# Panel 0 adjacency transposes: loading the second chunk pre-transposed and sharing the remaining turns between the vector and scalar engines

A Trainium2 kernel in raw Bass, reviewed for correctness before it was run.

## The reference

~~~python
import numpy as np
import jax
import jax.numpy as jnp
def _softmax(x, axis=-1):
    return jax.nn.softmax(x, axis=axis)
def _gelu(x):
    return jax.nn.gelu(x, approximate=True)
def _silu(x):
    return jax.nn.silu(x)
def _sigmoid(x):
    return jax.nn.sigmoid(x)
def _layernorm(x, axis=-1, eps=1e-05):
    m = jnp.mean(x, axis=axis, keepdims=True)
    v = jnp.var(x, axis=axis, keepdims=True)
    return (x - m) / jnp.sqrt(v + eps)
def _scatter_add(tgt, idx, src, axis=0):
    return tgt.at[idx].add(src)
def _segment_sum(src, seg, n):
    return jax.ops.segment_sum(src, seg, n)
kernel_name = 'mk_adj_preln_d1_adj_r2_351932'
def setup_inputs(seed: int=0):
    np.random.seed(seed)
    _w = jnp.asarray
    def _rec_inputs():
        import jax
        import jax.numpy as jnp
        _gk = jax.random.key(seed)
        x = 0.0001732 + 1 * jax.random.normal(jax.random.fold_in(_gk, 1), (5120, 64), jnp.float32)
        _w = (1.0 + jnp.arange(5120, dtype=jnp.float32)) ** (-0.5)
        _w = _w / _w.mean()
        _pij = jnp.clip(0.00078125 * _w[:, None] * _w[None, :], 0.0, 1.0)
        _a = jax.random.uniform(jax.random.fold_in(_gk, 2), (5120, 5120)) < _pij
        _af = _a.astype(jnp.float32)
        _af = _af * jax.random.uniform(jax.random.fold_in(_gk, 3), (5120, 5120), jnp.float32, 0.05, 0.02)
        adj = _af
        return (x, adj)
    x, adj = _rec_inputs()
    def _L0_gnn_setup():
        import jax, jax.numpy as jnp
        import numpy as np
        N_USERS = 2048
        N_ITEMS = 3072
        EMB = 64
        LN_EPS = 1e-05
        key = jax.random.key(seed)
        ks = jax.random.split(key, 10)
        N = N_USERS + N_ITEMS
        ego = jax.random.normal(ks[0], (N, EMB), jnp.float32)
        adj = (jax.random.uniform(ks[1], (N, N), jnp.float32) < 0.01).astype(jnp.float32) * 0.02
        xav = float(np.sqrt(6.0 / (EMB + EMB)))
        W_u = jax.random.uniform(ks[2], (EMB, EMB), jnp.float32, -xav, xav)
        W_i = jax.random.uniform(ks[3], (EMB, EMB), jnp.float32, -xav, xav)
        diag_u = jax.random.uniform(ks[4], (N_USERS,), jnp.float32, 0.99, 1.01)
        diag_i = jax.random.uniform(ks[5], (N_ITEMS,), jnp.float32, 0.99, 1.01)
        par_u = jax.random.uniform(ks[6], (2,), jnp.float32, 0.0, 0.99)
        par_i = jax.random.uniform(ks[7], (2,), jnp.float32, 0.0, 0.99)
        ln_gamma = jnp.ones((EMB,), jnp.float32)
        ln_beta = jnp.zeros((EMB,), jnp.float32)
        return {'ego_embeddings': ego, 'adj': adj, 'W_u': W_u, 'diag_u': diag_u, 'par_u': par_u, 'W_i': W_i, 'diag_i': diag_i, 'par_i': par_i, 'ln_gamma': ln_gamma, 'ln_beta': ln_beta}
    _L0_gnn_all = _L0_gnn_setup()
    _L0_gnn_in = {k: v for k, v in _L0_gnn_all.items() if k in ('W_u', 'diag_u', 'par_u', 'W_i', 'diag_i', 'par_i', 'ln_gamma', 'ln_beta')}
    del _L0_gnn_all
    return {'x': x, 'adj': adj, 'L0_gnn_W_u': _L0_gnn_in['W_u'], 'L0_gnn_diag_u': _L0_gnn_in['diag_u'], 'L0_gnn_par_u': _L0_gnn_in['par_u'], 'L0_gnn_W_i': _L0_gnn_in['W_i'], 'L0_gnn_diag_i': _L0_gnn_in['diag_i'], 'L0_gnn_par_i': _L0_gnn_in['par_i'], 'L0_gnn_ln_gamma': _L0_gnn_in['ln_gamma'], 'L0_gnn_ln_beta': _L0_gnn_in['ln_beta']}
def reference(x, adj, L0_gnn_W_u, L0_gnn_diag_u, L0_gnn_par_u, L0_gnn_W_i, L0_gnn_diag_i, L0_gnn_par_i, L0_gnn_ln_gamma, L0_gnn_ln_beta):
    import jax
    import jax.numpy as jnp
    def _L0_gnn_ref(ego_embeddings, adj, W_u, diag_u, par_u, W_i, diag_i, par_i, ln_gamma, ln_beta):
        import jax, jax.numpy as jnp
        import numpy as np
        N_USERS = 2048
        N_ITEMS = 3072
        EMB = 64
        LN_EPS = 1e-05
        nu = diag_u.shape[0]
        res = ego_embeddings
        ego_u = ego_embeddings[:nu]
        ego_i = ego_embeddings[nu:]
        u = par_u[0] * par_u[1] * (diag_u[:, None] * ego_u @ W_u) + ego_u
        i = par_i[0] * par_i[1] * (diag_i[:, None] * ego_i @ W_i) + ego_i
        e = jnp.concatenate([u, i], axis=0)
        h = adj @ (adj.T @ e)
        mu = jnp.mean(h, axis=-1, keepdims=True)
        var = jnp.var(h, axis=-1, keepdims=True)
        out = (h - mu) * jax.lax.rsqrt(var + LN_EPS) * ln_gamma + ln_beta + res
        return out
    h = jnp.maximum(_layernorm(x, axis=-1), 0.0)
    x = x + _L0_gnn_ref(h, adj, L0_gnn_W_u, L0_gnn_diag_u, L0_gnn_par_u, L0_gnn_W_i, L0_gnn_diag_i, L0_gnn_par_i, L0_gnn_ln_gamma, L0_gnn_ln_beta)
    return x
_drawn_inputs = setup_inputs
def setup_inputs(seed=0):
    import zlib
    import numpy as np
    out = dict(_drawn_inputs(seed))
    spreads = {'L0_gnn_ln_gamma': (1.0, 0.2), 'L0_gnn_ln_beta': (0.0, 0.1)}
    factors = {'L0_gnn_diag_u': 8.0, 'L0_gnn_W_i': 2.924, 'L0_gnn_diag_i': 8.0}
    for name, (base, spread) in spreads.items():
        noise = np.random.default_rng([zlib.crc32(name.encode()), seed]).standard_normal(out[name].shape)
        drawn = base * np.exp(spread * noise) if base else spread * noise
        out[name] = jnp.asarray(drawn.astype(out[name].dtype))
    for name, factor in factors.items():
        out[name] = (out[name] * factor).astype(out[name].dtype)
    return out
~~~

## The kernel before

This version passed the check below.

~~~python
from contextlib import ExitStack
import concourse.bass as bass
from concourse import mybir
P = 128
N = 5120
D = 64
N_USERS = 2048
CHUNK = 512
PANELS = N // CHUNK
BLOCKS = CHUNK // P
GROUPS = N // (2 * CHUNK)
GT = 2 * BLOCKS
TILES = N // P
USER_GROUPS = N_USERS // (2 * CHUNK)
TURNS = GROUPS * BLOCKS // 2
LAST = PANELS - 1
LAST_LOADED = (0, 1, 2, 3, 4)
LAST_TURNED = [m for m in range(GROUPS) if m not in LAST_LOADED]
LN_EPS = 1e-5
F32 = mybir.dt.float32
BF16 = mybir.dt.bfloat16
ALU = mybir.AluOpType
ACT = mybir.ActivationFunctionType
AX = mybir.AxisListType
def gnn_layer(nc, x, adj_rows, adj_cols, adj_last, w_u, w_i, diag, par_u, par_i, gamma, beta, out):
    ctx = ExitStack()
    with ctx:
        def sb(name, shape):
            return ctx.enter_context(nc.sbuf_tensor(name, shape, F32))
        def sem(name):
            return ctx.enter_context(nc.semaphore(name))
        turned = sb("turned", [P, 2, GROUPS, BLOCKS, CHUNK])
        direct = sb("direct", [P, GROUPS, BLOCKS, CHUNK])
        cols = sb("cols", [P, GROUPS, BLOCKS, CHUNK])
        xs = sb("xs", [P, TILES, D])
        e = sb("e", [P, TILES, D])
        ident = sb("ident", [P, P])
        centre = sb("centre", [P, P])
        wdiag = sb("wdiag", [P, 2, P])
        diag_s = sb("diag_s", [P, TILES])
        par = sb("par", [P, 2, 2])
        gamma_s = sb("gamma_s", [P, D])
        beta_s = sb("beta_s", [P, D])
        eps = sb("eps", [P, 1])
        centred = sb("centred", [P, 2, GT, D])
        squares = sb("squares", [P, 2, GT, D])
        scaled = sb("scaled", [P, 2, GT, D])
        mean = sb("mean", [P, 2, GT])
        var = sb("var", [P, 2, GT])
        rstd = sb("rstd", [P, 2, GT])
        across = sb("across", [P, 2, CHUNK])
        t_across = sb("t_across", [P, CHUNK])
        t = sb("t", [P, 2, BLOCKS, D])
        zeros = ctx.enter_context(nc.sbuf_tensor("zeros", [P, CHUNK], BF16))
        h_acc = ctx.enter_context(nc.psum_tensor("h_acc", [P, GROUPS, CHUNK], F32))
        t_acc = ctx.enter_context(nc.psum_tensor("t_acc", [P, CHUNK], F32))
        turn = ctx.enter_context(nc.psum_tensor("turn", [P, 2, CHUNK], F32))
        s_diag = sem("s_diag")
        s_vectors = sem("s_vectors")
        s_w = sem("s_w")
        s_turned = [[sem(f"s_turned{a}{m}") for m in range(GROUPS)] for a in range(2)]
        s_direct = [sem(f"s_direct{m}") for m in range(GROUPS)]
        s_cols = [sem(f"s_cols{m}") for m in range(GROUPS)]
        s_x = s_cols
        s_eps = sem("s_eps")
        s_zero = sem("s_zero")
        s_ident = sem("s_ident")
        s_centre_part = sem("s_centre_part")
        s_centre = sem("s_centre")
        s_sum = sem("s_sum")
        s_mean = sem("s_mean")
        s_centred = sem("s_centred")
        s_squares = sem("s_squares")
        s_var = sem("s_var")
        s_std = sem("s_std")
        s_rstd = sem("s_rstd")
        s_scale = sem("s_scale")
        s_h = sem("s_h")
        s_dh = sem("s_dh")
        s_dh_across = sem("s_dh_across")
        s_dh_copied = sem("s_dh_copied")
        s_dhw = sem("s_dhw")
        s_dhw_copied = sem("s_dhw_copied")
        s_dhw_back = sem("s_dhw_back")
        s_e = sem("s_e")
        s_res_part = sem("s_res_part")
        s_res = sem("s_res")
        s_first_done = sem("s_first_done")
        s_group_done = sem("s_group_done")
        s_turn_full = [sem(f"s_turn_full{b}") for b in range(2)]
        s_turn_kept = [sem(f"s_turn_kept{b}") for b in range(2)]
        s_t_across = sem("s_t_across")
        s_t_back = sem("s_t_back")
        s_t = sem("s_t")
        s_o_across = sem("s_o_across")
        s_o_centred = sem("s_o_centred")
        s_o_gamma = sem("s_o_gamma")
        s_o_scaled = sem("s_o_scaled")
        s_o_done = sem("s_o_done")
        s_out = sem("s_out")
        def middle_steps(eng, step):
            with eng.Fori(0, PANELS // 2 - 1) as i:
                step(2 * i + 1, 1, i)
                step(2 * i + 2, 0, i + 1)
        def turned_groups(g):
            return LAST_TURNED if isinstance(g, int) and g == LAST else list(range(GROUPS))
        def turns_before(g, m):
            return TURNS * (g + 1) + BLOCKS // 2 * turned_groups(g).index(m)
        def turns_before_0(m, chunk):
            return BLOCKS * m + BLOCKS // 2 * chunk
        def turned_loads(a, half):
            return half + 2 * a
        def rows_of(m):
            return slice(GT * m, GT * (m + 1))
        def by_tile(v, d=D):
            return v.unsqueeze(2).to_broadcast([P, GT, d])
        block = ctx.enter_context(nc.Block())
        @block.sync
        def _(sp):
            sp.dma_start(xs[:, 0:GT, :], x[:, 0:GT, :]).then_inc(s_x[0], 16)
            sp.dma_start(diag_s[:], diag).then_inc(s_diag, 16)
            for n, v in enumerate((par_u, par_i)):
                sp.dma_start(par[:, n, :], v.partition_broadcast(P)).then_inc(s_diag, 16)
            def load(where, what, signal):
                sp.dma_start(where.rearrange("p b c -> p (b c)"), what).then_inc(signal, 16)
            def load_cols(g, m):
                load(cols[:, m], adj_cols[g - 1, m], s_cols[m])
            def step(g, a):
                for m in range(GROUPS):
                    sp.wait_ge(s_group_done, GROUPS * (g - 1) + m + 1)
                    load(turned[:, a, m], adj_rows[g, m, 0], s_turned[a][m])
                    load(direct[:, m], adj_rows[g, m, 1], s_direct[m])
                    if not (isinstance(g, int) and g == 1):
                        load_cols(g - 1, m)
            for m in range(GROUPS):
                load(turned[:, 1, m], adj_rows[0, m, 0], s_turned[1][m])
                load(direct[:, m], adj_rows[0, m, 1], s_direct[m])
            step(1, 1)
            with sp.Fori(1, PANELS // 2) as i:
                step(2 * i, 0)
                step(2 * i + 1, 1)
            for m in range(GROUPS):
                sp.wait_ge(s_group_done, GROUPS * LAST + m + 1)
                if m in LAST_LOADED:
                    load(turned[:, 0, m], adj_last[LAST_LOADED.index(m)], s_turned[0][m])
                load_cols(LAST, m)
            for m in range(GROUPS):
                sp.wait_ge(s_o_done, m + 1)
                sp.dma_start(out[:, rows_of(m), :], xs[:, rows_of(m), :]).then_inc(s_out, 16)
            sp.wait_ge(s_out, 16 * GROUPS)
        @block.gpsimd
        def _(pool):
            nc.gpsimd.memset(eps[:], LN_EPS).then_inc(s_eps, 1)
            nc.gpsimd.memset(ident[:], 0.0).then_inc(s_zero, 1)
            nc.gpsimd.memset(wdiag[:], 0.0).then_inc(s_zero, 1)
            nc.gpsimd.memset(zeros[:], 0.0).then_inc(s_zero, 1)
            nc.gpsimd.memset(centre[:], 0.0).then_inc(s_zero, 1)
            pool.wait_ge(s_zero, 4)
            nc.gpsimd.affine_select(out=ident[:], in_=ident[:], compare_op=ALU.not_equal, fill=1.0, base=0,
                                    pattern=[[-1, P]], channel_multiplier=1).then_inc(s_ident, 1)
            for m in range(GROUPS):
                if m == 0:
                    pool.wait_ge(s_scale, 2)
                if m >= 2:
                    pool.wait_ge(s_dh_across, m - 1)
                pool.wait_ge(s_h, m + 1)
                nc.gpsimd.tensor_tensor(scaled[:, m % 2], e[:, rows_of(m), :], by_tile(diag_s[:, rows_of(m)]),
                                        ALU.mult).then_inc(s_dh, 1)
                nc.gpsimd.tensor_tensor(xs[:, rows_of(m), :], xs[:, rows_of(m), :], e[:, rows_of(m), :],
                                        ALU.add).then_inc(s_res_part, 1)
            pool.wait_ge(s_vectors, 32)
            for m in range(GROUPS):
                pool.wait_ge(s_res_part, m + 1)
                nc.gpsimd.tensor_tensor(xs[:, rows_of(m), :], xs[:, rows_of(m), :],
                                        beta_s[:].unsqueeze(1).to_broadcast([P, GT, D]),
                                        ALU.add).then_inc(s_res, 1)
            pool.wait_ge(s_res, GROUPS)
            for d in range(2):
                half = slice(D * d, D * (d + 1))
                nc.gpsimd.memset(centre[half, half], -1.0 / D).then_inc(s_centre_part, 1)
            pool.wait_ge(s_centre_part, 2)
            nc.gpsimd.affine_select(out=centre[:], in_=centre[:], compare_op=ALU.not_equal, fill=1.0 - 1.0 / D,
                                    base=0, pattern=[[-1, P]], channel_multiplier=1).then_inc(s_centre, 1)
        @block.scalar
        def _(act):
            for m in range(1, GROUPS):
                act.dma_start(xs[:, GT * m:GT * (m + 1), :], x[:, GT * m:GT * (m + 1), :]).then_inc(s_x[m], 16)
            act.wait_ge(s_zero, 4)
            for n, w in enumerate((w_u, w_i)):
                for d in range(2):
                    act.dma_start(wdiag[D * d:D * (d + 1), n, D * d:D * (d + 1)], w).then_inc(s_w, 16)
            act.dma_start(gamma_s[:], gamma.partition_broadcast(P)).then_inc(s_vectors, 16)
            act.dma_start(beta_s[:], beta.partition_broadcast(P)).then_inc(s_vectors, 16)
            def square(n):
                act.wait_ge(s_centred, n + 1)
                if n >= 2:
                    act.wait_ge(s_var, n - 1)
                nc.scalar.activation(squares[:, n % 2], centred[:, n % 2], ACT.Square).then_inc(s_squares, 1)
            def square_out(m):
                n = GROUPS + m
                act.wait_ge(s_o_centred, m + 1)
                act.wait_ge(s_var, n - 1)
                nc.scalar.activation(squares[:, n % 2], turn[:, m % 2].rearrange("p (k d) -> p k d", d=D),
                                     ACT.Square).then_inc(s_squares, 1)
            def std(n):
                act.wait_ge(s_var, n + 1)
                if n == 0:
                    act.wait_ge(s_eps, 1)
                nc.scalar.activation(var[:, n % 2], var[:, n % 2], ACT.Sqrt, bias=eps[:],
                                     scale=1.0 / D).then_inc(s_std, 1)
            def dh_across(m):
                act.wait_ge(s_dh_across, m + 1)
                if m >= 2:
                    act.wait_ge(s_dhw_back, m - 1)
                nc.scalar.copy(across[:, m % 2], h_acc[:, m]).then_inc(s_dh_copied, 1)
            def dhw_across(m):
                act.wait_ge(s_dhw, m + 1)
                nc.scalar.copy(across[:, m % 2], h_acc[:, m]).then_inc(s_dhw_copied, 1)
            def keep_turn(g, a, m, b):
                act.wait_ge(s_turn_full[b % 2], turns_before(g, m) + b // 2 + 1)
                nc.scalar.copy(turned[:, a, m, :, P * b:P * (b + 1)],
                               turn[:, b % 2].rearrange("p (k r) -> p k r", k=BLOCKS)
                               ).then_inc(s_turn_kept[b % 2], 1)
            def keep_t_across(g):
                act.wait_ge(s_first_done, g + 1)
                nc.scalar.copy(t_across[:], t_acc[:]).then_inc(s_t_across, 1)
            def step(g, a, half):
                for m in range(GROUPS):
                    if m == GROUPS - 1:
                        keep_t_across(g)
                    if m in turned_groups(g):
                        for b in range(1, BLOCKS, 2):
                            keep_turn(g, a, m, b)
            def keep_turn_0(m, chunk, blocks):
                for b in blocks:
                    act.wait_ge(s_turn_full[b % 2], turns_before_0(m, chunk) + b // 2 + 1)
                    where = (turned[:, 0, m, :, P * b:P * (b + 1)],
                             cols[:, m, b].rearrange("p (k r) -> p k r", k=BLOCKS))[chunk]
                    nc.scalar.copy(where, turn[:, b % 2].rearrange("p (k r) -> p k r", k=BLOCKS)
                                   ).then_inc(s_turn_kept[b % 2], 1)
            square(0)
            square(1)
            std(0)
            keep_turn_0(0, 0, range(2))
            dh_across(0)
            square(2)
            std(1)
            keep_turn_0(0, 0, range(2, BLOCKS))
            dhw_across(0)
            keep_turn_0(0, 1, range(BLOCKS))
            for m in range(GROUPS):
                if m + 3 < GROUPS:
                    square(m + 3)
                if m + 2 < GROUPS:
                    std(m + 2)
                if m + 1 < GROUPS:
                    dh_across(m + 1)
                    keep_turn_0(m + 1, 0, range(BLOCKS))
                    dhw_across(m + 1)
                    keep_turn_0(m + 1, 1, range(BLOCKS))
            keep_t_across(0)
            middle_steps(act, step)
            step(LAST, LAST % 2, LAST // 2)
            for m in range(GROUPS):
                act.wait_ge(s_group_done, GROUPS * PANELS + m + 1)
                if m >= 2:
                    act.wait_ge(s_o_centred, m - 1)
                nc.scalar.copy(across[:, m % 2], h_acc[:, m]).then_inc(s_o_across, 1)
                square_out(m)
                std(GROUPS + m)
        @block.vector
        def _(dve):
            def centre_rows(n, source):
                nc.vector.tensor_reduce(mean[:, n % 2], source, AX.X, ALU.add).then_inc(s_sum, 1)
                dve.wait_ge(s_sum, n + 1)
                nc.vector.tensor_scalar(mean[:, n % 2], mean[:, n % 2], 1.0 / D, None, ALU.mult).then_inc(s_mean, 1)
                dve.wait_ge(s_mean, n + 1)
                nc.vector.tensor_tensor(centred[:, n % 2], source, by_tile(mean[:, n % 2]),
                                        ALU.subtract).then_inc(s_centred, 1)
            def sum_squares(n):
                dve.wait_ge(s_squares, n + 1)
                nc.vector.tensor_reduce(var[:, n % 2], squares[:, n % 2], AX.X, ALU.add).then_inc(s_var, 1)
            def inverse_deviation(n):
                dve.wait_ge(s_std, n + 1)
                nc.vector.reciprocal(rstd[:, n % 2], var[:, n % 2]).then_inc(s_rstd, 1)
                dve.wait_ge(s_rstd, n + 1)
                return by_tile(rstd[:, n % 2])
            def centre_x(m):
                dve.wait_ge(s_x[m], 16)
                centre_rows(m, xs[:, rows_of(m), :])
            def layer_input(m):
                sum_squares(m)
                r = inverse_deviation(m)
                nc.vector.scalar_tensor_tensor(e[:, rows_of(m), :], centred[:, m % 2], 0.0, r,
                                               ALU.max, ALU.mult).then_inc(s_h, 1)
            def embed(m):
                dve.wait_ge(s_dhw_back, m + 1)
                dve.wait_ge(s_res_part, m + 1)
                nc.vector.tensor_tensor(e[:, rows_of(m), :], h_acc[:, m].rearrange("p (k d) -> p k d", d=D),
                                        e[:, rows_of(m), :], ALU.add).then_inc(s_e, 1)
            def keep_turn(g, a, m, b):
                dve.wait_ge(s_turn_full[0], turns_before(g, m) + b // 2 + 1)
                nc.vector.tensor_copy(turned[:, a, m, :, P * b:P * (b + 1)],
                                      turn[:, 0].rearrange("p (k r) -> p k r", k=BLOCKS)
                                      ).then_inc(s_turn_kept[0], 1)
            def keep_t(g, a):
                dve.wait_ge(s_t_back, g + 1)
                nc.vector.tensor_reduce(t[:, a], t_acc[:].rearrange("p (b s d) -> p b d s", b=BLOCKS, s=2),
                                        AX.X, ALU.add).then_inc(s_t, 1)
            def step(g, a, half):
                for m in range(GROUPS):
                    if m in turned_groups(g):
                        keep_turn(g, a, m, 0)
                    if m == GROUPS - 1:
                        keep_t(g, a)
                    if m in turned_groups(g):
                        keep_turn(g, a, m, 2)
            centre_x(0)
            dve.wait_ge(s_diag, 48)
            for n, (lo, hi) in enumerate(((0, N_USERS // P), (N_USERS // P, TILES))):
                nc.vector.tensor_scalar(diag_s[:, lo:hi], diag_s[:, lo:hi], par[:, n, 0:1], par[:, n, 1:2],
                                        ALU.mult, ALU.mult).then_inc(s_scale, 1)
            for m in range(1, GROUPS + 2):
                if m < GROUPS:
                    centre_x(m)
                if m <= GROUPS:
                    layer_input(m - 1)
                if m >= 2:
                    embed(m - 2)
            keep_t(0, 0)
            middle_steps(dve, step)
            step(LAST, LAST % 2, LAST // 2)
            gamma_rows = gamma_s[:].unsqueeze(1).to_broadcast([P, GT, D])
            for m in range(GROUPS):
                n = GROUPS + m
                sum_squares(n)
                if m == 0:
                    dve.wait_ge(s_vectors, 32)
                nc.vector.tensor_tensor(scaled[:, m % 2], turn[:, m % 2].rearrange("p (k d) -> p k d", d=D),
                                        gamma_rows, ALU.mult).then_inc(s_o_gamma, 1)
                r = inverse_deviation(n)
                dve.wait_ge(s_o_gamma, m + 1)
                nc.vector.tensor_tensor(scaled[:, m % 2], scaled[:, m % 2], r, ALU.mult).then_inc(s_o_scaled, 1)
                dve.wait_ge(s_o_scaled, m + 1)
                dve.wait_ge(s_res, m + 1)
                res = xs[:, rows_of(m), :].rearrange("p (s b) d -> p b s d", s=2)
                nc.vector.tensor_tensor(res, scaled[:, m % 2].rearrange("p (b s) d -> p b s d", s=2), res,
                                        ALU.add).then_inc(s_o_done, 1)
        @block.tensor
        def _(pe):
            def dh_turn(m):
                if m == 0:
                    pe.wait_ge(s_ident, 1)
                pe.wait_ge(s_dh, m + 1)
                for b in range(BLOCKS):
                    last = nc.tensor.transpose(h_acc[:, m, P * b:P * (b + 1)],
                                               scaled[:, m % 2, 2 * b:2 * b + 2, :].rearrange("p k d -> p (k d)"),
                                               ident[:])
                last.then_inc(s_dh_across, 1)
            def dh_weights(m):
                if m == 0:
                    pe.wait_ge(s_w, 64)
                pe.wait_ge(s_dh_copied, m + 1)
                nc.tensor.matmul(h_acc[:, m], wdiag[:, int(m >= USER_GROUPS)], across[:, m % 2],
                                 start=True, stop=True).then_inc(s_dhw, 1)
            def dhw_turn(m):
                pe.wait_ge(s_dhw_copied, m + 1)
                for b in range(BLOCKS):
                    last = nc.tensor.transpose(h_acc[:, m, P * b:P * (b + 1)],
                                               across[:, m % 2, P * b:P * (b + 1)], ident[:])
                last.then_inc(s_dhw_back, 1)
            def clear(m):
                pe.wait_ge(s_e, m + 1)
                nc.tensor.matmul(h_acc[:, m], zeros[:, 0:P], zeros[:], start=True, stop=False,
                                 skip_group_check=True)
            def first(g, buffer, loads, m):
                pe.wait_ge(s_turned[buffer][m], 16 * loads)
                pe.wait_ge(s_direct[m], 16 * (g + 1))
                for k in range(BLOCKS):
                    for s, rows in enumerate((turned[:, buffer, m, k], direct[:, m, k])):
                        last = nc.tensor.matmul(t_acc[D * s:D * (s + 1), :], e[:, GT * m + BLOCKS * s + k, :], rows,
                                                start=(m == 0 and k == 0),
                                                stop=(m == GROUPS - 1 and k == BLOCKS - 1))
                if m == GROUPS - 1:
                    last.then_inc(s_first_done, 1)
                return last
            def turn_block(rows, b):
                for k in range(BLOCKS):
                    last = nc.tensor.transpose(turn[:, b % 2, P * k:P * (k + 1)], rows[:, k, P * b:P * (b + 1)],
                                               ident[:])
                last.then_inc(s_turn_full[b % 2], 1)
            def turn_blocks(g, a, m, blocks):
                for b in blocks:
                    pe.wait_ge(s_turn_kept[b % 2], turns_before(g, m) + b // 2)
                    turn_block(turned[:, a, m], b)
            def turn_blocks_0(m, chunk, blocks):
                if 0 in blocks:
                    pe.wait_ge((s_turned[1][m], s_direct[m])[chunk], 16)
                for b in blocks:
                    before = turns_before_0(m, chunk) + b // 2
                    if before:
                        pe.wait_ge(s_turn_kept[b % 2], before)
                    turn_block((turned[:, 1, m], direct[:, m])[chunk], b)
            def second_waits(g, m):
                pe.wait_ge(s_cols[m], 16 * (g + 1))
                if m in turned_groups(g):
                    for b in range(2):
                        pe.wait_ge(s_turn_kept[b], turns_before(g, m) + 2)
                else:
                    pe.wait_ge(s_turned[0][m], 16 * (turned_loads(0, LAST // 2) + 1))
                if m == 0:
                    pe.wait_ge(s_t, g + 1)
            def second(g, a, m, blocks):
                for b in blocks:
                    if m in turned_groups(g):
                        chunk0 = turned[:, a, m, :, P * b:P * (b + 1)]
                    else:
                        chunk0 = turned[:, 0, m, b]
                    for s, rows in enumerate((chunk0, cols[:, m, b])):
                        last = nc.tensor.matmul(h_acc[D * s:D * (s + 1), m], t[:, a, b, :], rows, start=False,
                                                stop=(isinstance(g, int) and g == LAST and b == BLOCKS - 1),
                                                skip_group_check=True)
                return last
            def t_turn(g):
                pe.wait_ge(s_t_across, g + 1)
                for b in range(BLOCKS):
                    last = nc.tensor.transpose(t_acc[:, P * b:P * (b + 1)], t_across[:, P * b:P * (b + 1)], ident[:])
                    if isinstance(g, int) and g == 0 and b == 0:
                        last.then_inc(s_group_done, 1)
                last.then_inc(s_t_back, 1)
            def step(g, a, half):
                for m in range(GROUPS):
                    if m == 0:
                        pe.wait_ge(s_t, g)
                    first(g, a, turned_loads(a, half), m)
                    turns = m in turned_groups(g)
                    if turns:
                        turn_blocks(g, a, m, (0, 1))
                    second_waits(g - 1, m)
                    second(g - 1, 1 - a, m, (0, 1))
                    if m == GROUPS - 1:
                        t_turn(g)
                    if turns:
                        turn_blocks(g, a, m, (2, 3))
                    second(g - 1, 1 - a, m, (2, 3)).then_inc(s_group_done, 1)
            def out_turn(m):
                if m == 0:
                    pe.wait_ge(s_centre, 1)
                pe.wait_ge(s_o_across, m + 1)
                if m >= 2:
                    pe.wait_ge(s_squares, GROUPS + m - 1)
                    pe.wait_ge(s_o_gamma, m - 1)
                else:
                    pe.wait_ge(s_turn_kept[m], TURNS * PANELS + BLOCKS // 2 * len(LAST_TURNED))
                for b in range(BLOCKS):
                    last = nc.tensor.matmul(turn[:, m % 2, P * b:P * (b + 1)],
                                            across[:, m % 2, P * b:P * (b + 1)], centre[:], start=True, stop=True)
                last.then_inc(s_o_centred, 1)
            pe.wait_ge(s_ident, 1)
            turn_blocks_0(0, 0, range(2))
            dh_turn(0)
            turn_blocks_0(0, 0, range(2, BLOCKS))
            dh_weights(0)
            dhw_turn(0)
            turn_blocks_0(0, 1, range(BLOCKS))
            for m in range(GROUPS):
                clear(m)
                last = first(0, 1, 1, m)
                if m + 1 < GROUPS:
                    last.then_inc(s_group_done, 1)
                    dh_turn(m + 1)
                    turn_blocks_0(m + 1, 0, range(BLOCKS))
                    dh_weights(m + 1)
                    dhw_turn(m + 1)
                    turn_blocks_0(m + 1, 1, range(BLOCKS))
            t_turn(0)
            middle_steps(pe, step)
            step(LAST, LAST % 2, LAST // 2)
            for m in range(GROUPS):
                second_waits(LAST, m)
                second(LAST, LAST % 2, m, (0, 1))
                if m >= 1:
                    out_turn(m - 1)
                second(LAST, LAST % 2, m, (2, 3)).then_inc(s_group_done, 1)
            out_turn(GROUPS - 1)
def kernel(x, adj, L0_gnn_W_u, L0_gnn_diag_u, L0_gnn_par_u, L0_gnn_W_i, L0_gnn_diag_i, L0_gnn_par_i,
           L0_gnn_ln_gamma, L0_gnn_ln_beta):
    import concourse.bacc as bacc
    import numpy as np
    from concourse.bass_utils import run_bass_kernel_spmd
    def tiles(v):
        v = np.asarray(v)
        return np.ascontiguousarray(np.swapaxes(v.reshape(TILES, P, *v.shape[1:]), 0, 1))
    by_rows = np.asarray(adj).reshape(GROUPS, 2, BLOCKS, P, PANELS, CHUNK)
    by_cols = np.asarray(adj).reshape(GROUPS, 2, CHUNK, PANELS, BLOCKS, P)[:, 1, :, 1:]
    last_by_cols = np.asarray(adj).reshape(GROUPS, 2, CHUNK, PANELS, BLOCKS, P)[:, 0, :, LAST]
    arrays = {
        "x": tiles(x),
        "adj_rows": np.ascontiguousarray(by_rows.transpose(4, 0, 1, 3, 2, 5)).reshape(
            PANELS, GROUPS, 2, P, BLOCKS * CHUNK),
        "adj_cols": np.ascontiguousarray(by_cols.transpose(2, 0, 4, 3, 1)).reshape(
            PANELS - 1, GROUPS, P, BLOCKS * CHUNK),
        "adj_last": np.ascontiguousarray(last_by_cols[list(LAST_LOADED)].transpose(0, 3, 2, 1)).reshape(
            len(LAST_LOADED), P, BLOCKS * CHUNK),
        "w_u": np.asarray(L0_gnn_W_u),
        "w_i": np.asarray(L0_gnn_W_i),
        "diag": tiles(np.concatenate([np.asarray(L0_gnn_diag_u), np.asarray(L0_gnn_diag_i)])),
        "par_u": np.asarray(L0_gnn_par_u),
        "par_i": np.asarray(L0_gnn_par_i),
        "gamma": np.asarray(L0_gnn_ln_gamma),
        "beta": np.asarray(L0_gnn_ln_beta),
    }
    nc = bacc.Bacc("TRN2", target_bir_lowering=False, num_devices=1)
    ins = [nc.dram_tensor(name, a.shape, F32, kind="ExternalInput").ap() for name, a in arrays.items()]
    out = nc.dram_tensor("out", (P, TILES, D), F32, kind="ExternalOutput").ap()
    gnn_layer(nc, *ins, out)
    got = run_bass_kernel_spmd(nc, [arrays], core_ids=[0]).results[0]["out"]
    return np.ascontiguousarray(np.swapaxes(got, 0, 1)).reshape(N, D)
~~~

## The change

In panel 0 the kernel used to transpose both 512-row chunks of every group on the tensor engine, and the scalar engine copied all of the results out of PSUM. The change loads the second chunk's column form from HBM by default, by extending `adj_cols` to all ten panels, and keeps the on-chip turn only for groups listed in `FIRST_BOTH`, which is empty here. The remaining panel 0 turns are split as in later panels: the vector engine evacuates `turn[:, 0]` and the scalar engine evacuates `turn[:, 1]`. The turn and load counts are re-derived from `FIRST_BOTH`, so the split can be tuned.

~~~diff
--- before.py
+++ after.py
@@ -12,8 +12,9 @@
 GT = 2 * BLOCKS
 TILES = N // P
 USER_GROUPS = N_USERS // (2 * CHUNK)
 TURNS = GROUPS * BLOCKS // 2
+FIRST_BOTH = ()
 LAST = PANELS - 1
 LAST_LOADED = (0, 1, 2, 3, 4)
 LAST_TURNED = [m for m in range(GROUPS) if m not in LAST_LOADED]
 LN_EPS = 1e-5
@@ -104,13 +105,17 @@
                 step(2 * i + 2, 0, i + 1)
         def turned_groups(g):
             return LAST_TURNED if isinstance(g, int) and g == LAST else list(range(GROUPS))
         def turns_before(g, m):
-            return TURNS * (g + 1) + BLOCKS // 2 * turned_groups(g).index(m)
+            return TURNS * g + BLOCKS // 2 * (len(FIRST_BOTH) + turned_groups(g).index(m))
         def turns_before_0(m, chunk):
-            return BLOCKS * m + BLOCKS // 2 * chunk
+            return BLOCKS // 2 * (m + chunk + sum(n < m for n in FIRST_BOTH))
+        def cols_loads(g, m):
+            return g + 1 + (m not in FIRST_BOTH)
         def turned_loads(a, half):
             return half + 2 * a
+        def turned_into_0(m, chunk, b):
+            return (turned[:, 0, m, :, P * b:P * (b + 1)], cols[:, m, b].rearrange("p (k r) -> p k r", k=BLOCKS))[chunk]
         def rows_of(m):
             return slice(GT * m, GT * (m + 1))
         def by_tile(v, d=D):
             return v.unsqueeze(2).to_broadcast([P, GT, d])
@@ -123,15 +128,15 @@
                 sp.dma_start(par[:, n, :], v.partition_broadcast(P)).then_inc(s_diag, 16)
             def load(where, what, signal):
                 sp.dma_start(where.rearrange("p b c -> p (b c)"), what).then_inc(signal, 16)
             def load_cols(g, m):
-                load(cols[:, m], adj_cols[g - 1, m], s_cols[m])
+                load(cols[:, m], adj_cols[g, m], s_cols[m])
             def step(g, a):
                 for m in range(GROUPS):
                     sp.wait_ge(s_group_done, GROUPS * (g - 1) + m + 1)
                     load(turned[:, a, m], adj_rows[g, m, 0], s_turned[a][m])
                     load(direct[:, m], adj_rows[g, m, 1], s_direct[m])
-                    if not (isinstance(g, int) and g == 1):
+                    if not (isinstance(g, int) and g == 1 and m in FIRST_BOTH):
                         load_cols(g - 1, m)
             for m in range(GROUPS):
                 load(turned[:, 1, m], adj_rows[0, m, 0], s_turned[1][m])
                 load(direct[:, m], adj_rows[0, m, 1], s_direct[m])
@@ -232,33 +237,33 @@
                         for b in range(1, BLOCKS, 2):
                             keep_turn(g, a, m, b)
             def keep_turn_0(m, chunk, blocks):
                 for b in blocks:
-                    act.wait_ge(s_turn_full[b % 2], turns_before_0(m, chunk) + b // 2 + 1)
-                    where = (turned[:, 0, m, :, P * b:P * (b + 1)],
-                             cols[:, m, b].rearrange("p (k r) -> p k r", k=BLOCKS))[chunk]
-                    nc.scalar.copy(where, turn[:, b % 2].rearrange("p (k r) -> p k r", k=BLOCKS)
-                                   ).then_inc(s_turn_kept[b % 2], 1)
+                    act.wait_ge(s_turn_full[1], turns_before_0(m, chunk) + b // 2 + 1)
+                    nc.scalar.copy(turned_into_0(m, chunk, b), turn[:, 1].rearrange("p (k r) -> p k r", k=BLOCKS)
+                                   ).then_inc(s_turn_kept[1], 1)
             square(0)
             square(1)
             std(0)
-            keep_turn_0(0, 0, range(2))
+            keep_turn_0(0, 0, (1,))
             dh_across(0)
             square(2)
             std(1)
-            keep_turn_0(0, 0, range(2, BLOCKS))
+            keep_turn_0(0, 0, (3,))
             dhw_across(0)
-            keep_turn_0(0, 1, range(BLOCKS))
+            if 0 in FIRST_BOTH:
+                keep_turn_0(0, 1, (1, 3))
             for m in range(GROUPS):
                 if m + 3 < GROUPS:
                     square(m + 3)
                 if m + 2 < GROUPS:
                     std(m + 2)
                 if m + 1 < GROUPS:
                     dh_across(m + 1)
-                    keep_turn_0(m + 1, 0, range(BLOCKS))
+                    keep_turn_0(m + 1, 0, (1, 3))
                     dhw_across(m + 1)
-                    keep_turn_0(m + 1, 1, range(BLOCKS))
+                    if m + 1 in FIRST_BOTH:
+                        keep_turn_0(m + 1, 1, (1, 3))
             keep_t_across(0)
             middle_steps(act, step)
             step(LAST, LAST % 2, LAST // 2)
             for m in range(GROUPS):
@@ -302,8 +307,14 @@
                 dve.wait_ge(s_turn_full[0], turns_before(g, m) + b // 2 + 1)
                 nc.vector.tensor_copy(turned[:, a, m, :, P * b:P * (b + 1)],
                                       turn[:, 0].rearrange("p (k r) -> p k r", k=BLOCKS)
                                       ).then_inc(s_turn_kept[0], 1)
+            def keep_turn_0(m, chunk):
+                for b in (0, 2):
+                    dve.wait_ge(s_turn_full[0], turns_before_0(m, chunk) + b // 2 + 1)
+                    nc.vector.tensor_copy(turned_into_0(m, chunk, b),
+                                          turn[:, 0].rearrange("p (k r) -> p k r", k=BLOCKS)
+                                          ).then_inc(s_turn_kept[0], 1)
             def keep_t(g, a):
                 dve.wait_ge(s_t_back, g + 1)
                 nc.vector.tensor_reduce(t[:, a], t_acc[:].rearrange("p (b s d) -> p b d s", b=BLOCKS, s=2),
                                         AX.X, ALU.add).then_inc(s_t, 1)
@@ -325,9 +336,12 @@
                     centre_x(m)
                 if m <= GROUPS:
                     layer_input(m - 1)
                 if m >= 2:
+                    keep_turn_0(m - 2, 0)
                     embed(m - 2)
+                    if m - 2 in FIRST_BOTH:
+                        keep_turn_0(m - 2, 1)
             keep_t(0, 0)
             middle_steps(dve, step)
             step(LAST, LAST % 2, LAST // 2)
             gamma_rows = gamma_s[:].unsqueeze(1).to_broadcast([P, GT, D])
@@ -401,9 +415,9 @@
                     if before:
                         pe.wait_ge(s_turn_kept[b % 2], before)
                     turn_block((turned[:, 1, m], direct[:, m])[chunk], b)
             def second_waits(g, m):
-                pe.wait_ge(s_cols[m], 16 * (g + 1))
+                pe.wait_ge(s_cols[m], 16 * cols_loads(g, m))
                 if m in turned_groups(g):
                     for b in range(2):
                         pe.wait_ge(s_turn_kept[b], turns_before(g, m) + 2)
                 else:
@@ -450,9 +464,9 @@
                 if m >= 2:
                     pe.wait_ge(s_squares, GROUPS + m - 1)
                     pe.wait_ge(s_o_gamma, m - 1)
                 else:
-                    pe.wait_ge(s_turn_kept[m], TURNS * PANELS + BLOCKS // 2 * len(LAST_TURNED))
+                    pe.wait_ge(s_turn_kept[m], TURNS * LAST + BLOCKS // 2 * (len(FIRST_BOTH) + len(LAST_TURNED)))
                 for b in range(BLOCKS):
                     last = nc.tensor.matmul(turn[:, m % 2, P * b:P * (b + 1)],
                                             across[:, m % 2, P * b:P * (b + 1)], centre[:], start=True, stop=True)
                 last.then_inc(s_o_centred, 1)
@@ -461,9 +475,10 @@
             dh_turn(0)
             turn_blocks_0(0, 0, range(2, BLOCKS))
             dh_weights(0)
             dhw_turn(0)
-            turn_blocks_0(0, 1, range(BLOCKS))
+            if 0 in FIRST_BOTH:
+                turn_blocks_0(0, 1, range(BLOCKS))
             for m in range(GROUPS):
                 clear(m)
                 last = first(0, 1, 1, m)
                 if m + 1 < GROUPS:
@@ -471,9 +486,10 @@
                     dh_turn(m + 1)
                     turn_blocks_0(m + 1, 0, range(BLOCKS))
                     dh_weights(m + 1)
                     dhw_turn(m + 1)
-                    turn_blocks_0(m + 1, 1, range(BLOCKS))
+                    if m + 1 in FIRST_BOTH:
+                        turn_blocks_0(m + 1, 1, range(BLOCKS))
             t_turn(0)
             middle_steps(pe, step)
             step(LAST, LAST % 2, LAST // 2)
             for m in range(GROUPS):
@@ -491,16 +507,16 @@
     def tiles(v):
         v = np.asarray(v)
         return np.ascontiguousarray(np.swapaxes(v.reshape(TILES, P, *v.shape[1:]), 0, 1))
     by_rows = np.asarray(adj).reshape(GROUPS, 2, BLOCKS, P, PANELS, CHUNK)
-    by_cols = np.asarray(adj).reshape(GROUPS, 2, CHUNK, PANELS, BLOCKS, P)[:, 1, :, 1:]
+    by_cols = np.asarray(adj).reshape(GROUPS, 2, CHUNK, PANELS, BLOCKS, P)[:, 1]
     last_by_cols = np.asarray(adj).reshape(GROUPS, 2, CHUNK, PANELS, BLOCKS, P)[:, 0, :, LAST]
     arrays = {
         "x": tiles(x),
         "adj_rows": np.ascontiguousarray(by_rows.transpose(4, 0, 1, 3, 2, 5)).reshape(
             PANELS, GROUPS, 2, P, BLOCKS * CHUNK),
         "adj_cols": np.ascontiguousarray(by_cols.transpose(2, 0, 4, 3, 1)).reshape(
-            PANELS - 1, GROUPS, P, BLOCKS * CHUNK),
+            PANELS, GROUPS, P, BLOCKS * CHUNK),
         "adj_last": np.ascontiguousarray(last_by_cols[list(LAST_LOADED)].transpose(0, 3, 2, 1)).reshape(
             len(LAST_LOADED), P, BLOCKS * CHUNK),
         "w_u": np.asarray(L0_gnn_W_u),
         "w_i": np.asarray(L0_gnn_W_i),
~~~

## The check

The check is the build for the chip, then a run in the instruction-level simulator with its race detector on. The run must end, and the outputs must be finite and agree with the reference within bounds. The ways it can end:

A. it passes
B. a data race: two accesses to the same memory (SBUF, PSUM or DRAM) that nothing orders, a PSUM bank conflict among them
C. a semaphore race: a wait that different increments can meet, or an increment or clear that is not ordered with a wait and can change what the wait sees
D. deadlock or hang: instructions wait on each other for ever, whether the build finds the cycle, the simulator stops, or the run times out
E. NaN or inf turns up in an output or on the way
F. wrong values: finite, but they differ from the reference by more than the check allows
G. a read of memory that was never written or still holds another tile's data, or an access out of bounds
H. the build refuses the kernel: no space, an operand or instruction that the hardware rules do not allow, or a check of the builder such as low-precision accumulation
I. the chip stops the program with an error

## The review, before the run

The constants are GROUPS=5, BLOCKS=4, PANELS=10, TURNS=10, LAST=9, with `LAST_TURNED` and `FIRST_BOTH` both empty.

**Deadlock in the panel 0 prologue (highest risk).** The vector engine now sits in the turn loop, and its `keep_turn_0(m - 2, 0)` comes after `centre_x(m)` and `layer_input(m - 1)`.
- PE turns b=0 and b=1 of group 0 without any kept wait, then runs `dh_turn(0)`. That needs `s_dh`≥1, then `s_h`≥1, then `std(0)`, which precedes any turn copy on ACT.
- PE b=2 waits for `s_turn_kept[0]`≥1, which comes from DVE iteration m=2 after `layer_input(1)`. That needs ACT `std(1)`.
- ACT reaches `std(1)` after `keep_turn_0(0, 0, (1,))`, `dh_across(0)` and `square(2)`. These need PE b=1, `dh_turn(0)`, `layer_input(0)` and `centre_x(2)`, all already reachable.
- ACT b=3 needs `s_turn_full[1]`≥2. PE issues it after b=2, so it is released.
- `dhw_across(0)`, `dhw_turn(0)` and `embed(0)` follow.
- In general, ACT trip m does `square(m+3)`, `std(m+2)`, `dh_across(m+1)`, turns, `dhw_across(m+1)`. DVE does `centre_x(m+3)`, `layer_input(m+2)`, turns of m+1, `embed(m+1)`. PE does `clear(m)`, `first`, `dh_turn(m+1)`, turns.
- Each wait points to earlier work, so no cycle exists. The tail trips m=5 and m=6 on DVE only drop stages.

**Turn counts.**
- `turns_before_0(m, 0)` is 2m. Each buffer gets two turns per group, so 10 in panel 0.
- PE waits for 2m + b//2 kept; the copiers wait for 2m + b//2 + 1 full. These match.
- `turns_before(1, 0)` is 10, which is exactly the panel 0 total.
- Steps 1 to 8 add 80 and step 9 adds none, so the total is 90. `out_turn` waits for `TURNS * LAST + 0` = 90.
- `second_waits(0, m)` asks for 2m+2 from both buffers, so both copiers of that group are done. `second_waits(8, m)` asks for at most 90.
- `s_turn_kept[0]` is now raised only by DVE and `s_turn_kept[1]` only by ACT, so no mixed increments remain.

**`s_cols`, shared with `s_x`.**
- The x load gives 16, and `cols` for panels 0 to 9 give ten more loads.
- `cols_loads(g, m)` is g+2. For g=0 the wait is 32 and for g=9 it is 176, which is eleven loads.
- The panel 0 load is issued after `sp.wait_ge(s_group_done, ... m + 1)`, which means `first(0, m)` ended (group 4 uses the first transpose of `t_turn(0)`).
- That chain runs through `s_e`, `s_h` and `centre_x(m)`. The x load has therefore landed and its wait at 16 has passed before another increment can reach the semaphore.
- Each later load of `cols[:, m]` follows the `second` that read it, through `s_group_done`.

**Buffers.**
- `turned[:, 0, m]` receives b=0,2 from DVE and b=1,3 from ACT. The columns are disjoint and all four are covered before `second(0, 0, m)`. The DMA for panel 2 waits for that `second`.
- `turned[:, 1, m]` is read by the turns and by `first(0)` before panel 1 overwrites it.
- `direct` is now read only by `first`.
- `cols` has no writer before its panel 0 DMA, so there is no overwrite hazard; PE reads it only after its wait for `s_cols[m]` at 32, so there is no unwritten read.

**PSUM.** `turn[:, 0]` and `turn[:, 1]` are separate 2 KiB banks, with one reader engine each in this phase. PE refills each only after the kept count. The h_acc and t_acc handshakes are untouched.

**Layout.** `by_cols` without the panel slice has shape (5, 512, 10, 4, 128). Its transpose (2,0,4,3,1) gives (10, 5, 128, 4, 512), matching the new reshape. `load_cols` now uses `adj_cols[g, m]`, where SP passes g−1: indices 0 to 8 in the steps and 9 at the end. All are in bounds.

**Shapes and numerics.** The DVE copy uses the same [128, 4, 128] fp32 views as the existing `keep_turn`. Loading the column form gives the same values as turning it on chip.

**Least trusted place.** `g + 1 + (m not in FIRST_BOTH)` adds a Python bool to a loop expression. A bool is an int, so it should fold to g+2. The prologue interlock comes second, but it closes above.

Chances: A 93%, B 1.5%, C 1.5%, D 1.5%, E 0.3%, F 0.7%, G 0.5%, H 0.9%, I 0.1%.

Forecast: A.

## The result

The version passed the check.

## Which parts matter

Each of these was run through the same check:

- the change without its part at lines 127 to 240 (from `load(cols[:, m], adj_cols[g - 1, m], s_cols[m])`) of the kernel before: deadlocked ("DeadlockException: Deadlock detected! / simulate(): machine quiescent with 7 timeline(s) still parked — deadlock: /   core 0 I-1791: parked on SemWait { wait: SyncWait { sync_type: semaphore, id: 96, ant_name: Some("barrier_Pool_Activation_PE_DVE_SP_gather"), wait_mode: sem_ge_imm, wait_value: Some(4), wait_reg: None }, receive_overhead_ns: 8 }")
- the change without its part at lines 306 to 330 (from `def keep_t(g, a):`) of the kernel before: deadlocked ("DeadlockException: Deadlock detected! / simulate(): machine quiescent with 25 timeline(s) still parked — deadlock: /   core 0 I-329: parked on SemWait { wait: SyncWait { sync_type: semaphore, id: 136, ant_name: Some("s_h"), wait_mode: sem_ge_imm, wait_value: Some(3), wait_reg: None }, receive_overhead_ns: 35 }")
- the change without its part at lines 405 to 465 (from `pe.wait_ge(s_cols[m], 16 * (g + 1))`) of the kernel before: deadlocked ("DeadlockException: Deadlock detected! / simulate(): machine quiescent with 19 timeline(s) still parked — deadlock: /   core 0 I-332: parked on SemWait { wait: SyncWait { sync_type: semaphore, id: 138, ant_name: Some("s_dh_across"), wait_mode: sem_ge_imm, wait_value: Some(2), wait_reg: None }, receive_overhead_ns: 8 }")

## Why

Four places carry the risk. The runs decide part of three of them.

**The panel 0 load of `cols`.** Each `s_cols[m]` gets 16 from the `xs` load and 16 from each of ten `cols` loads. PE waits for `16 * cols_loads(g, m)`, which is 32 for panel 0 and 176 for panel 9. The run without the part at lines 127 to 240 shows the pairing. The scalar body in that part does the same for odd b as the new one, so the SP lines are what differ.
- SP then skips the panel 0 load, and `s_cols[0]` stays at 16. PE, in its first loop trip, `step(1, 1)`, group 0, stands at `second_waits(0, 0)` and asks for 32.
- SP stands in the first trip of its own loop, `step(2, 0)`, group 0, at `s_group_done` >= 6. Panel 0 gives five, and the sixth comes from PE's `second`, after its wait. The load that would raise `s_cols[0]` is behind SP's wait.

The printed line names only a barrier, so this chain is counted from the code.

**Evacuation of `turn[:, 0]`.** In panel 0 only the vector engine empties it. The run without lines 306 to 330 removes those copies.
- PE stands at b=2 of `turn_blocks_0(0, 0, range(2, BLOCKS))`, waiting for `s_turn_kept[0]` >= 1, ahead of `dhw_turn(0)`.
- The vector engine stands at `embed(0)` in its trip m=2, waiting for `s_dhw_back`. `layer_input(2)` belongs to trip m=3, so `s_h` stays at 2.
- The tool shows `s_h` with wait value 3, which is the gpsimd wait for m=2.

The order of `keep_turn_0(m - 2, 0)` before `embed(m - 2)` matters for the same reason: swapped, `embed` would wait for a PE step that waits for the copy. The swap was not run.

**Turns of chunk 1.** They must vanish on all three engines together. The run without lines 405 to 465 brings back `turn_blocks_0(0, 1, range(BLOCKS))` for group 0.
- PE gets through b=0 and b=1. For b=2, the vector engine takes the stray turns for group 1's: its wait `s_turn_full[0]` >= 3 is met by the wrong block.
- At b=3 PE waits for `s_turn_kept[1]` >= 3. That copy is ACT's `keep_turn_0(1, 0, (1, 3))`, behind `dh_across(1)`, which waits for `s_dh_across` >= 2.
- `dh_turn(1)` raises it, and stands later in PE's code. The tool shows `s_dh_across` with wait value 2. Gpsimd's trip m=3 asks for the same value, so the line does not say which engine it is.

**The turn totals.** Panel 0 now gives 10 turns per bank, equal to `turns_before(1, 0)`. Panels 1 to 8 add 80 and panel 9 none. `out_turn` asks for `TURNS * LAST + BLOCKS // 2 * (len(FIRST_BOTH) + len(LAST_TURNED))`, which is 90. The old expression gives 100, which nobody would reach; alone, not run.

Two slips inside the third part, the old `out_turn` count and the old `s_cols` wait, are hidden, because that deadlock comes first. The old wait `16 * (g + 1)` alone would be met at 16 by the `xs` load, so PE could read `cols` before its first DMA. A non-empty `FIRST_BOTH` is likewise not run.

The index shift holds by shapes: without `1:`, `adj_cols` has ten panels, `load_cols` uses `adj_cols[g, m]`, and SP passes 0 to 9. The passing run supports the values; an index slip alone was not run.

## On a chip

The pass does not show that panel 0 is faster, since the change trades on-chip turns for five more 1 MiB loads from HBM; nothing shown times it. The two copying engines read separate PSUM banks (`turn[:, 0]` and `turn[:, 1]`), which the Trainium skill's PSUM page reports as clean on trn2; no chip run of this kernel is shown.

## The review in hindsight

The forecast was right. Two steps decided it. The first followed the prologue engine by engine: "PE b=2 waits for `s_turn_kept[0]`≥1, which comes from DVE iteration m=2 after `layer_input(1)`". It then checked that ACT reaches `std(1)` before anything that needs that copy. The run without the vector copies deadlocks at that very link. The second was the count of `s_cols`, including the 16 that the `xs` load puts there, which makes 32 the right wait for panel 0.

The later trips rest on a general claim, which held: "Each wait points to earlier work, so no cycle exists". It lists the vector order, turns then `embed(m+1)`, and does not add that the reverse order would close a cycle.

The place named as least trusted, the Python bool in `cols_loads`, was harmless. The heading had put the prologue interlock first, and each of the three runs with a part left out ended in a deadlock, two of them in that prologue.

## What to carry to other kernels

When a transfer or copy moves to another engine or to a DMA, recount every semaphore it touches over all trips, including increments from an unrelated first use of the same semaphore. Remove or add the producer, the copier and the waiter together: in the runs above, each of three one-sided versions deadlocked. When an engine takes on a copy, place it before any wait on that engine that depends on the copied buffer being free. Remember that a stray producer can satisfy a counting wait meant for a later block.
